# A change to a kernel

A Trainium2 kernel in raw Bass. Each change is traced through the code before it is run; then its result is given, and at the end why.

## The inputs

From the reference program:

~~~python
kernel_name = 'mk_prb_d1_jaxref_r4_77c3dc'
_drawn_inputs = setup_inputs
def setup_inputs(seed: int=0):
    np.random.seed(seed)
    _w = jnp.asarray
    def _L0_attn_setup():
        import jax, jax.numpy as jnp
        import numpy as np
        B, S, DIN, DIM = (1, 1024, 256, 256)
        NH, NKV = (16, 4)
        HD = DIM // NH
        GS = NH // NKV
        key = jax.random.key(seed)
        ks = jax.random.split(key, 5)
        def w(k, shape, fan_in):
            return jax.random.normal(k, shape, jnp.float32) * fan_in ** (-0.5)
        return {'x': jax.random.normal(ks[0], (B, S, DIN), jnp.float32), 'wq': w(ks[1], (DIM, DIN), DIN), 'wk': w(ks[2], (NKV * HD, DIN), DIN), 'wv': w(ks[3], (NKV * HD, DIN), DIN), 'wo': w(ks[4], (DIM, DIM), DIM)}
    _L0_attn_in = _L0_attn_setup()
    def _L0_ffn_setup():
        import jax, jax.numpy as jnp
        import numpy as np
        B, N, D = (4, 1024, 256)
        E, S, F = (16, 64, 512)
        DO = 256
        EPS = 1e-05
        def _layernorm(x, g, b):
            mu = jnp.mean(x, axis=-1, keepdims=True)
            var = jnp.mean(jnp.square(x - mu), axis=-1, keepdims=True)
            return (x - mu) * jax.lax.rsqrt(var + EPS) * g + b
        key = jax.random.key(seed)
        ks = jax.random.split(key, 8)
        d = {'x': jax.random.normal(ks[0], (B, N, D), dtype=jnp.float32), 'norm_g': jnp.ones((D,), jnp.float32), 'norm_b': jnp.zeros((D,), jnp.float32), 'slot_g': jnp.ones((D,), jnp.float32), 'slot_b': jnp.zeros((D,), jnp.float32), 'scale': jnp.ones((1,), jnp.float32), 'slot_embeds': jax.random.normal(ks[1], (E, S, D), jnp.float32) / np.sqrt(D), 'Wg': jax.random.normal(ks[2], (E, D, F), jnp.float32) * np.sqrt(2.0 / (D + F)), 'bg': jnp.zeros((E, F), jnp.float32), 'Wu': jax.random.normal(ks[3], (E, D, F), jnp.float32) * np.sqrt(2.0 / (D + F)), 'bu': jnp.zeros((E, F), jnp.float32), 'Wd': jax.random.normal(ks[4], (E, F, DO), jnp.float32) * np.sqrt(2.0 / (F + DO)), 'bd': jnp.zeros((E, DO), jnp.float32)}
        return d
    _L0_ffn_in = _L0_ffn_setup()
    _d = {'L0_attn_x': _L0_attn_in['x'], 'L0_attn_wq': _L0_attn_in['wq'], 'L0_attn_wk': _L0_attn_in['wk'], 'L0_attn_wv': _L0_attn_in['wv'], 'L0_attn_wo': _L0_attn_in['wo'], 'L0_ffn_norm_g': _L0_ffn_in['norm_g'], 'L0_ffn_norm_b': _L0_ffn_in['norm_b'], 'L0_ffn_slot_g': _L0_ffn_in['slot_g'], 'L0_ffn_slot_b': _L0_ffn_in['slot_b'], 'L0_ffn_scale': _L0_ffn_in['scale'], 'L0_ffn_slot_embeds': _L0_ffn_in['slot_embeds'], 'L0_ffn_Wg': _L0_ffn_in['Wg'], 'L0_ffn_bg': _L0_ffn_in['bg'], 'L0_ffn_Wu': _L0_ffn_in['Wu'], 'L0_ffn_bu': _L0_ffn_in['bu'], 'L0_ffn_Wd': _L0_ffn_in['Wd'], 'L0_ffn_bd': _L0_ffn_in['bd']}
    _x0 = _d['L0_attn_x']
    _d['L0_attn_x'] = jax.random.normal(jax.random.fold_in(jax.random.key(seed), 1), (4, 2048, 256), dtype=_x0.dtype)
    del _x0
    return _d
def setup_inputs(seed=0):
    import zlib
    import numpy as np
    out = dict(_drawn_inputs(seed))
    spreads = {'L0_ffn_norm_g': (1.0, 0.2),
     'L0_ffn_norm_b': (0.0, 0.1),
     'L0_ffn_slot_g': (1.0, 0.2),
     'L0_ffn_slot_b': (0.0, 0.1),
     'L0_ffn_bg': (0.0, 0.1),
     'L0_ffn_bu': (0.0, 0.1),
     'L0_ffn_bd': (0.0, 0.1)}
    factors = {}
    for name, (base, spread) in spreads.items():
        noise = np.random.default_rng([zlib.crc32(name.encode()), seed]).standard_normal(out[name].shape)
        drawn = base * np.exp(spread * noise) if base else spread * noise
        out[name] = jnp.asarray(drawn.astype(out[name].dtype))
    for name, factor in factors.items():
        out[name] = (out[name] * factor).astype(out[name].dtype)
    return out
~~~

## The kernel

This version passes the check below. Parts that the changes do not touch are left out, as marked.

~~~python
from contextlib import ExitStack
import concourse.bass as bass
from concourse import mybir
ALU = mybir.AluOpType
ACT = mybir.ActivationFunctionType
AX = mybir.AxisListType
F32 = mybir.dt.float32
BF16 = mybir.dt.bfloat16
F32R = mybir.dt.float32r
RMAX = bass.bass_isa.ReduceOp.max
P = 128
B, S, D = 4, 2048, 256
NH, NKV, HD = 16, 4, 16
GS = NH // NKV
E, SL, F = 16, 64, 512
NS = E * SL
DK = D // P
EPS = 1e-5
LOW = -3.0e38
TOK = B * S
CH = 512
TPC = CH // P
CPB = S // CH
# ... lines 24 to 32 stand in the diff
        self.nc, self.ctx, self.tag = nc, ctx, tag
    def sb(self, name, shape, dt=F32):
        return self.ctx.enter_context(self.nc.sbuf_tensor(f"{self.tag}_{name}", shape, dt))
    def ps(self, name, shape, dt=F32):
        return self.ctx.enter_context(self.nc.psum_tensor(f"{self.tag}_{name}", shape, dt))
    def sem(self, name):
        return self.ctx.enter_context(self.nc.semaphore(f"{self.tag}_{name}"))
def wait_apart(eng, sem, value, passed):
    eng.wait_ge(sem, value)
    eng.sem_inc(passed, 1)
def prepare(nc, w, io):
    with ExitStack() as ctx:
# ... lines 45 to 47 left out
        se = a.sb("se", [P, SB, D])
# ... lines 49 to 51 left out
        st, mv, rs = a.sb("st", [P, SB, 6]), a.sb("mv", [P, SB, 2]), a.sb("rs", [P, SB])
        bank = a.ps("bank", [P, 8, 512])
# ... lines 54 to 60 stand in the diff
                     w["wqT"][:, :, :].rearrange("p k n -> p (k n)"), P))
        jobs.append(([(wkv[:, k * P:(k + 1) * P], P, k * P) for k in range(DK)],
# ... lines 63 to 69 left out
        jobs.append(([(gb[:, :], 2 * DK, 0)], w["gbT"][:, :], P))
# ... lines 71 to 74 left out
        with nc.Block() as block:
            @block.sync
            def _(sp):
# ... lines 78 to 83 left out
                sp.dma_start(bgr[:], io["bg"]).then_inc(loaded, 16)
                sp.dma_start(bur[:], io["bu"]).then_inc(loaded, 16)
                for t, v in ((sg, "slot_g"), (sbb, "slot_b")):
                    for h in range(2):
                        sp.dma_start(t[:, h * P:(h + 1) * P],
                                     io[v][h * P:(h + 1) * P].partition_broadcast(P)).then_inc(loaded, 16)
                for i, v in enumerate(("norm_g", "norm_b")):
                    sp.dma_start(gb[i * DK:(i + 1) * DK, :],
                                 io[v].rearrange("(k p) -> k p", p=P)).then_inc(loaded, 16)
                sp.dma_start(sc[:], io["scale"].partition_broadcast(P)).then_inc(loaded, 16)
            @block.gpsimd
            def _(pool):
                nc.gpsimd.memset(w["power"][:], -0.5).then_inc(zeroed, 1)
                nc.gpsimd.memset(ident[:], 0.0).then_inc(zeroed, 1)
                pool.wait_ge(zeroed, 2)
# ... lines 99 to 113 stand in the diff
                n = 0
                def after(ins):
                    nonlocal n
                    ins.then_inc(step, 1)
                    n += 1
                dve.wait_ge(loaded, 16 * (NLOAD + 1))
                for t in range(SB):
                    after(nc.vector.bn_stats(st[:, t, :], se[:, t, :]))
                dve.wait_ge(step, n)
                for t in range(SB):
# ... lines 124 to 130 left out
                for t in range(SB):
                    after(nc.vector.tensor_tensor(se[:, t, :], se[:, t, :], sg[:], ALU.mult))
                dve.wait_ge(step, n)
                for t in range(SB):
                    after(nc.vector.tensor_tensor(se[:, t, :], se[:, t, :], sbb[:], ALU.add))
                dve.wait_ge(step, n)
                for t in range(SB):
                    nc.vector.tensor_scalar(se[:, t, :], se[:, t, :], sc[:, 0:1], None, ALU.mult).then_inc(scaled, 1)
                for i, (parts, dest, _) in enumerate(jobs):
                    dve.wait_ge(turned, i + 1)
# ... lines 141 to 149 stand in the diff
                        dve.wait_ge(high, i - 5)
                        k, h = divmod(i - 6, 2)
                        nc.vector.tensor_tensor(w["seTl"][:, k, h * 512:(h + 1) * 512], src, dest.bitcast(F32),
                                                ALU.subtract).then_inc(kept, 1)
                    else:
# ... lines 155 to 161 stand in the diff
                        pe.wait_ge(scaled, SB)
                    if i >= 8:
                        pe.wait_ge(kept, i - 7)
                    for src, rows, col in parts:
                        last = nc.tensor.transpose(bank[:, i % 8, col:col + rows], src, ident[0:rows, 0:rows])
                    last.then_inc(turned, 1)
def project(nc, w, io, scr):
    with ExitStack() as ctx:
        a = Alloc(nc, ctx, "proj")
        passed = a.sem("passed")
        x = a.sb("x", [P, 2, TPC, D])
        xn = a.sb("xn", [P, 2, TPC, D])
        y = a.sb("y", [P, 2, TPC, D])
# ... lines 175 to 182 stand in the diff
        yTp = a.ps("yTp", [P, DK, CH])
        pj = a.ps("pj", [P, 3, CH])
        vp = a.ps("vp", [P, TPC, 2 * 64])
        sem = a.sem
        x_in = [sem(f"x_in{q}") for q in range(2)]
        out = [sem(f"out{q}") for q in range(2)]
        st_done = [sem(f"st_done{r}") for r in range(2)]
        rs_ready = [sem(f"rs_ready{r}") for r in range(2)]
# ... lines 191 to 203 stand in the diff
        def steps(step, eng):
            step(0, 0, 0)
            step(1, 0, 1)
            with eng.Fori(1, NCH // 2 - 2) as j:
                for q in range(2):
                    step(2 * j + q, j, q)
            for i in range(NCH - 4, NCH):
                step(i, i // 2, i % 2)
        known = lambda i: isinstance(i, int)
        with nc.Block() as block:
            @block.sync
            def _(sp):
                for s, n in credits:
                    sp.sem_inc(s, n)
                for i in range(2):
                    sp.dma_start(x[:, i], io["x"][i]).then_inc(x_in[i], 16)
# ... lines 220 to 229 stand in the diff
                    sp.dma_start(scr["v_out"][i], v[:, q].rearrange("p g t c -> p (g t c)")).then_inc(out[q], 16)
                with sp.Fori(0, NCH // 2) as j:
                    for q in range(2):
                        chunk(2 * j + q, j, q)
                for q in range(2):
                    sp.wait_ge(out[q], 16 * NOUT * (NCH // 2 + 1))
            @block.vector
            def _(dve):
                nc.vector.memset(v[:], 0.0).then_inc(v_init, 1)
                dve.wait_ge(v_init, 1)
                nc.vector.memset(v[:, :, :, :, HD:HD + 1], 1.0).then_inc(v_ones, 1)
                def stats(r, i, j, q):
# ... lines 242 to 250 left out
                    wait_apart(dve, st_done[r], i * 2 * TPC + TPC, passed)
                    for t in range(TPC):
                        nc.vector.bn_aggr(mv[:, r, q, t, :], st[:, r, t, :]).then_inc(st_done[r], 1)
                def norm(r, i, j, q):
                    src, dst, ready = ((x, xn, xn_ready), (xn, y, y_ready))[r]
                    dve.wait_ge(st_done[r], i * 2 * TPC + 2 * TPC)
                    dve.wait_ge(rs_ready[r], i + 1)
                    if r == 1:
                        dve.wait_ge(out[q], 16 * NOUT * j + 16 * NOUT)
# ... lines 260 to 262 left out
                    for t in range(TPC):
                        nc.vector.tensor_scalar(dst[:, q, t], src[:, q, t], mv[:, r, q, t, 0:1],
# ... lines 265 to 275 stand in the diff
                    if not known(i) or i + 1 <= LAST:
                        norm(0, i + 1, j + q, 1 - q)
# ... lines 278 to 288 left out
            def _(pool):
                def roots(r, i, q):
                    wait_apart(pool, st_done[r], i * 2 * TPC + 2 * TPC, passed)
                    nc.gpsimd.tensor_scalar(rs[:, r, q], mv[:, r, q, :, 1], EPS, None, ALU.add).then_inc(eps_added[r], 1)
# ... lines 293 to 312 stand in the diff
                steps(step, pool)
            @block.scalar
            def _(act):
                act.wait_ge(v_ones, 1)
                def x_turned(i, j, q):
                    if not known(i) or i >= 2:
                        act.wait_ge(pj_ready, 3 * (i - 1))
                    for k in range(DK):
                        act.wait_ge(xT_ready, DK * i + k + 1)
                        nc.scalar.copy(xT[:, q, k, :], xTp[:, k, :]).then_inc(xT_kept, 1)
                    if not known(i) or i + 2 <= LAST:
                        act.wait_ge(xn_ready, i * TPC + 3 * TPC)
                        act.dma_start(x[:, q], io["x"][i + 2]).then_inc(x_in[q], 16)
                def values(i, q):
                    act.wait_ge(vp_ready, i + 2)
                    nc.scalar.copy(v[:, q, :, :, 0:HD],
                                   vp[:, :, 0:64].rearrange("p t (g d) -> p g t d", g=NKV)).then_inc(v_ready, 1)
                def step(i, j, q):
                    if not known(i) or i >= 1:
                        values(i - 1, 1 - q)
                    act.wait_ge(out[q], 16 * NOUT * j + 16 * NOUT)
                    for s in range(3):
                        r = rows(s)
                        act.wait_ge(pj_ready, 3 * i + s + 1)
# ... lines 337 to 349 stand in the diff
                                             scale=w["gbT"][:, k:k + 1],
                                             bias=w["gbT"][:, DK + k:DK + k + 1]).then_inc(yT_kept, 1)
# ... lines 352 to 355 left out
            def _(pe):
                def turn_x(i, q):
                    pe.wait_ge(xn_ready, i * TPC + 3 * TPC)
                    for k in range(DK):
                        pe.wait_ge(xT_kept, DK * i + k + 1)
                        for t in range(TPC):
                            last = nc.tensor.transpose(xTp[:, k, t * P:(t + 1) * P], xn[:, q, t, k * P:(k + 1) * P],
                                                       idn[:])
                        last.then_inc(xT_ready, 1)
                def turn_y(i, q):
                    pe.wait_ge(y_ready, i * TPC + TPC)
                    for k in range(DK):
                        pe.wait_ge(yT_kept, DK * i + k + 1)
                        for t in range(TPC):
                            last = nc.tensor.transpose(yTp[:, k, t * P:(t + 1) * P], y[:, q, t, k * P:(k + 1) * P],
                                                       idn[:])
                        last.then_inc(yT_ready, 1)
# ... lines 373 to 379 stand in the diff
                                                    stop=(k == DK - 1))
                        last.then_inc(pj_ready, 1)
                def turn_v(i):
                    pe.wait_ge(v_ready, i + 1)
                    wait_apart(pe, vT_ready, i + 1, passed)
                    for t in range(TPC):
                        last = nc.tensor.transpose(vp[:, t, 0:64], vT[:, t * P:(t + 1) * P], idn[0:64, 0:64])
                    last.then_inc(vp_ready, 1)
# ... lines 388 to 396 left out
                turn_v(LAST)
# ... lines 398 to 404 stand in the diff
    LEAD = 20
    STEPS = NU * NKV
    ROWS = GS * TPC
    last_max = {}
    for n, (c, h, t, j) in enumerate(MAXES):
        last_max[c] = n + 1
    diag = [u for u, (c, kb) in enumerate(UNITS) if kb >= TPC * c]
    ends = [u for u, (c, kb) in enumerate(UNITS) if kb == TPC * (c + 1) - 1]
# ... lines 413 to 427 stand in the diff
        sT = a.ps("sT", [P, GS, CH])
        mb = a.ps("mb", [P, NBANK, CH])
        acc = a.ps("acc", [P, CH])
        sem = a.sem
        loaded = [sem(f"loaded{g}") for g in range(NKV)]
        m_rows = [sem(f"m_rows{c}") for c in range(CPB)]
        c_out = [sem(f"c_out{c}") for c in range(CPB)]
        (ones_set, sT_ready, exp_done, mask_done, pv_done, mb_ready, mb_used, m_step, nm_ready,
         cT_ready, rz_ready) = (
# ... lines 437 to 443 stand in the diff
            lo, hi = MPS * (s + LEAD), MPS * (s + LEAD + 1) if s < STEPS else 0
            return [(g, c) for g in range(limit) for c in range(CPB) if lo < g * NM + last_max[c] <= hi]
# ... lines 446 to 449 left out
        NMC = NKV * CPB
        def run(step_fn, eng):
            for s in range(-LEAD, 0):
                step_fn(0, s, False, NKV)
# ... lines 454 to 469 left out
        batch_no = {limit: numbered(range(TAIL), True, limit) for limit in (NKV, NKV + 1)}
        PER_BATCH = len(batch_no[NKV + 1])
# ... lines 472 to 477 left out
        with nc.Block() as block:
            @block.sync
            def _(sp):
# ... lines 481 to 493 stand in the diff
                        if e[0] == "x":
                            continue
# ... lines 496 to 504 stand in the diff
                    if main and limit > NKV and s > 0 and s % NU == 0 and s <= STEPS:
                        g = s // NU - 1
                        sp.wait_ge(pv_done, b * STEPS + s + 4)
                        load(b + 1, g)
                run(step, sp)
                for c in range(CPB):
                    sp.wait_ge(c_out[c], 16 * (B * NKV + 1))
            @block.gpsimd
            def _(pool):
                def step(b, s, main, limit):
                    if main and s < STEPS and s % NU in diag:
                        u = s % NU
                        c, kb = UNITS[u]
                        off = (kb - TPC * c) * P
                        wait_apart(pool, exp_done, 2 * (b * STEPS + s) + 4, passed)
# ... lines 520 to 527 left out
            def _(act):
                def step(b, s, main, limit):
                    n = b * STEPS + s
                    if main and s < STEPS:
                        c, kb = UNITS[s % NU]
                        off = max(0, kb - TPC * c) * P
                        act.wait_ge(pv_done, n + 1)
                        for hf in range(2):
                            act.wait_ge(sT_ready, 2 * n + hf + 1)
                            nc.scalar.activation(pr[:, s % 4, 2 * hf:2 * hf + 2, off:CH],
                                                 sT[:, 2 * hf:2 * hf + 2, off:CH], ACT.Exp,
                                                 scale=float(HD) ** -0.5).then_inc(exp_done, 1)
                    if main:
                        for g, c in c_events(s, 1):
                            m = b * NMC + g * CPB + c
                            act.wait_ge(pv_done, b * STEPS + s - 1 + 5)
                            act.wait_ge(rz_ready, m + 1)
                            nc.scalar.copy(cT[:, c % 2, :], acc[:, :]).then_inc(cT_ready, 1)
                with act.Fori(0, B) as b:
                    for s in range(STEPS + 2):
# ... lines 548 to 557 stand in the diff
                        nc.vector.tensor_reduce(dst, mb[:, bank, :], AX.X, ALU.max).then_inc(mb_used, 1)
                    else:
# ... lines 560 to 566 stand in the diff
                    for e in entries(s, main, limit):
                        n, bank = place(b, s, limit, e)
                        if e[0] == "x":
                            take_max(e[1], n, bank)
                            continue
                        kind, g, c = e
# ... lines 573 to 580 stand in the diff
                            nc.vector.reciprocal(rz[:, :, :], ct[:, :, :, HD]).then_inc(rz_ready, 1)
                            dve.wait_ge(rz_ready, b * NMC + g * CPB + c + 3)
                            dve.wait_ge(c_out[c], 16 * (b * NKV + g) + 16)
                            nc.vector.tensor_tensor(cn[:, c].rearrange("p t (h d) -> p t h d", h=GS),
                                                    ct[:, :, :, 0:HD],
                                                    rz[:, :, :].unsqueeze(3).to_broadcast([P, TPC, GS, HD]),
                                                    ALU.mult).then_inc(mb_used, 1)
                    for g, c in m_events(s, limit):
                        n = b * NMC + g * CPB + c
                        last = entries(s, main, limit)[-1]
                        dve.wait_ge(mb_used, place(b, s, limit, last)[0] + 1 + NBANK)
# ... lines 592 to 604 stand in the diff
                        pe.wait_ge(mb_used, n + 1)
                        if e[0] == "x":
                            k = e[1]
# ... lines 608 to 622 stand in the diff
                            for t in range(TPC):
                                last = nc.tensor.transpose(mb[:, bank, t * P:(t + 1) * P],
                                                           cT[:, c % 2, t * P:(t + 1) * P], w["ident"][:])
                        last.then_inc(mb_ready, 1)
                def values(b, s):
                    c, kb = UNITS[s % NU]
                    g, n = s // NU, b * STEPS + s
                    off = max(0, kb - TPC * c) * P
                    pe.wait_ge(exp_done, 2 * n + 4)
                    if s % NU in diag:
                        pe.wait_ge(mask_done, b * len(diag) * NKV + g * len(diag) + diag.index(s % NU) + 1)
                    if kb == 0:
                        pe.wait_ge(cT_ready, b * NMC + g * CPB + c + 1)
                    for h in range(GS):
                        last = nc.tensor.matmul(acc[VW * h:VW * (h + 1), off:CH], v[:, g, kb, :],
                                                pr[:, s % 4, h, off:CH], start=(kb == 0),
                                                stop=(kb == TPC * (c + 1) - 1), skip_group_check=True)
                    last.then_inc(pv_done, 1)
                def step(b, s, main, limit):
                    todo = entries(s, main, limit)
                    tail = min(1, sum(e[0] == "x" for e in todo))
                    if main and s < STEPS:
                        c, kb = UNITS[s % NU]
                        g, n = s // NU, b * STEPS + s
                        off = max(0, kb - TPC * c) * P
                        if kb == 0:
# ... lines 649 to 657 stand in the diff
                    else:
                        fill(b, s, limit, todo[:len(todo) - tail])
# ... lines 660 to 663 left out
def dispatch(nc, w, scr):
    HB = SB // 2
    with ExitStack() as ctx:
        a = Alloc(nc, ctx, "dis")
        passed = a.sem("passed")
# ... lines 669 to 685 left out
        sem = a.sem
# ... lines 687 to 690 left out
        (ones_set, lp_ready, lg_ready, nr_ready, cm_done, ca_ready, e1_ready, d_ready, rz_ready, sl_ready, slT_ready, slT_kept) = (
            sem(n) for n in ("ones_set", "lp_ready", "lg_ready", "nr_ready", "cm_done", "ca_ready", "e1_ready",
                             "d_ready", "rz_ready", "sl_ready", "slT_ready",
                             "slT_kept"))
# ... lines 695 to 697 left out
        credits = [(dl_ready, TPB), (slT_kept, DK * SB), (ca_ready, 2), (e_out0, 16), (e_out1, 16),
                   (z_out, 16), (s_out, 16 * 2 * SB), (lg_ready, 2), (sub_p, TPB), (sub_v, TPB), (d_free, 2)]
        bank = lambda s: (lp if s < HB else dp)[:, s % HB, :]
        with nc.Block() as block:
# ... lines 702 to 739 left out
            def _(act):
                with act.Fori(0, B) as b:
# ... lines 742 to 755 left out
                    for n in range(2 * TPB + 1):
                        if n < 2 * TPB:
                            hf, t = divmod(n, TPB)
# ... lines 759 to 761 left out
                        if n > 0:
                            m = n - 1
                            hf, t = divmod(m, TPB)
# ... lines 765 to 778 left out
            def _(dve):
# ... lines 780 to 792 left out
                def low(b, m):
                    hf, t = divmod(m, TPB)
# ... lines 795 to 903 left out
def experts(nc, w, io, scr):
    FB = F // P
    RB = B * SL // P
    with ExitStack() as ctx:
        a = Alloc(nc, ctx, "exp")
        wg, wu = a.sb("wg", [P, 2, DK, F]), a.sb("wu", [P, 2, DK, F])
        wd = a.sb("wd", [P, 2, FB, D])
# ... lines 911 to 914 left out
        passed = a.sem("passed")
# ... lines 916 to 925 left out
        sem = a.sem
# ... lines 927 to 932 left out
        credits = [(gu_ready, 2), (gate_ready, FB), (h_ready, FB), (o_ready, 2), (eo_ready, 2 * RB),
                   (out[0], 16 * B), (out[1], 16 * B)]
        with nc.Block() as block:
# ... lines 936 to 1047 left out
            def _(pe):
# ... lines 1049 to 1063 left out
                def down(e, j, q):
# ... lines 1065 to 1067 left out
                    for r in range(RB):
                        for f in range(FB):
                            last = nc.tensor.matmul(op[:, q, r, :], h[:, q, f, r * P:(r + 1) * P], wd[:, q, f, :],
# ... lines 1071 to 1081 left out
def combine(nc, w, io, scr):
    NB = 4
    with ExitStack() as ctx:
# ... lines 1085 to 1094 left out
        part = a.sb("part", [P, 2, D])
# ... lines 1096 to 1098 left out
        sem = a.sem
# ... lines 1100 to 1107 left out
        credits = [(turned, NB), (e1l_kept, 2), (cl_kept, 2), (m_ready, 2), (o_ready, NB), (rz_ready, 1),
                   (out[0], 16), (out[1], 16)]
        H2 = TPB // 2
        with nc.Block() as block:
# ... lines 1112 to 1198 left out
            def _(pe):
                pe.wait_ge(wo_split, 1)
                with pe.Fori(0, B) as b:
                    for t in range(TPB + 1):
                        if t < TPB:
# ... lines 1204 to 1211 left out
                            for k in range(DK):
                                last = nc.tensor.transpose(tp[:, q, 2, k * P:(k + 1) * P], c[:, t % NB, k * P:(k + 1) * P],
                                                           w["ident"][:])
                            last.then_inc(turned, 1)
                        if t > 0:
# ... lines 1217 to 1228 left out
                            for s in range(SB):
                                for lhs, rhs in ((e1h, eoh), (e1h, eol), (e1l, eoh)):
                                    last = nc.tensor.matmul(mp[:, q, 0:D], lhs[:, q, s, :], rhs[:, b, s, :],
                                                            start=(s == 0 and rhs is eoh and lhs is e1h),
                                                            stop=(s == SB - 1 and lhs is e1l))
                            last.then_inc(m_ready, 1)
def block_kernel(nc, x, wq, wk, wv, wo, norm_g, norm_b, slot_g, slot_b, scale, slot_embeds,
# ... lines 1236 to 1243 stand in the diff
    c_d = dram("context", [B, S, D])
    e_d = dram("slot_exps", [B, TPB, P, NS])
    z_d = dram("slot_sums", [B, P, TPB])
    s_d = dram("slots", [E, P, DK, B * SL])
    o_d = dram("expert_out", [B, NS, D])
# ... lines 1249 to 1254 left out
        "Wg": Wg.rearrange("e (k p) f -> e p k f", p=P), "Wu": Wu.rearrange("e (k p) f -> e p k f", p=P),
        "Wd": Wd.rearrange("e (k p) o -> e p k o", p=P),
# ... lines 1257 to 1263 stand in the diff
        "v_in": v_d.rearrange("(b c) p g x -> b p g c x", b=B),
        "y": y_d, "y_in": y_d.rearrange("(b c) p t d -> b c p t d", b=B),
# ... lines 1266 to 1272 left out
        "eo_in": o_d.rearrange("b (s p) d -> b p s d", p=P),
    }
# ... lines 1275 to 1285 stand in the diff
        attend(nc, w, scr)
        dispatch(nc, w, scr)
        experts(nc, w, io, scr)
        combine(nc, w, io, scr)
# ... lines 1290 to 1292 left out
_OUTS = [((B, S, D), 'float32')]
# ... lines 1294 to 1304 left out
    for i, (shape, dtype) in enumerate(_OUTS):
# ... lines 1306 to 1311 left out
~~~

## The check

Each version is built for the chip and then run in the instruction-level simulator with its race detector on. The run must end, and the outputs must be finite and agree with the reference within bounds. A version can fail by a data race, a semaphore race, a deadlock, NaN or inf, wrong values, a read of memory that it has not written, or a refusal by the build. The simulator fills memory that was never written with NaN and refuses most reads of bytes that still belong to an earlier tile. The race detector takes semaphore waits and drains, with what follows from them, as order. Queue order serves between TensorE's matmuls and transposes, except in the row-tile case below; on another engine it does not order a compute instruction's write after an earlier compute instruction's read, whatever the distance. It also counts as data races, when nothing orders them, two engines on one PSUM bank and 32-partition quadrant, reads included; two matmuls from different row tiles of one tiling mode into one bank and quadrant; and two Pool instructions in which different Q7 cores both read or both write the same 16 partitions, the cores being counted from each operand's start partition. A wait on an engine's compute instruction covers its earlier compute instructions. Most reads of SBUF or PSUM bytes last written under another tensor's name are refused, padding included.

## Change 1, to the kernel above

~~~diff
--- before.py
+++ after.py
@@ -24,9 +24,12 @@
 NCH = TOK // CH
 TPB = S // P
 SB = NS // P
-Q_PART = (0, 0, 1, 1, 0, 2)
-K_PART = (0, 1, 0, 1, 2, 0)
+Q_PART = (0, 0, 1)
+K_PART = (0, 1, 0)
 KR = HD * len(Q_PART)
+RG = 64
+NRG = P // RG
+HL = GS // NRG
 VW = 32
 class Alloc:
     def __init__(self, nc, ctx, tag):
@@ -54,7 +57,7 @@
         loaded, zeroed, made = a.sem("loaded"), a.sem("zeroed"), a.sem("made")
         rooted, high = a.sem("rooted"), a.sem("high")
         step, scaled, turned, kept = a.sem("step"), a.sem("scaled"), a.sem("turned"), a.sem("kept")
-        ident, identb = w["ident"], w["identb"]
+        ident = w["ident"]
         NLOAD = 13
         jobs = []
         jobs.append(([(wq[:, m, k * P:(k + 1) * P], P, (k * DK + m) * P) for k in range(DK) for m in range(DK)],
@@ -99,15 +102,14 @@
                 nc.gpsimd.affine_select(out=ident[:], in_=ident[:], compare_op=ALU.not_equal, fill=1.0, base=0,
                                         pattern=[[-1, P]], channel_multiplier=1).then_inc(made, 1)
                 nc.gpsimd.memset(w["causal"][:], 0.0).then_inc(zeroed, 1)
-                pool.wait_ge(zeroed, 3)
+                nc.gpsimd.memset(w["ones"][:].bitcast(F32), 1.0).then_inc(zeroed, 1)
+                pool.wait_ge(zeroed, 4)
                 tri = w["causal"][:, CH - P:CH]
                 nc.gpsimd.affine_select(out=tri, in_=tri, compare_op=ALU.is_ge, fill=LOW, base=0,
                                         pattern=[[-1, P]], channel_multiplier=1).then_inc(made, 1)
-                pool.wait_ge(made, 1)
-                nc.gpsimd.tensor_copy(identb[:], ident[:]).then_inc(made, 1)
                 pool.wait_ge(step, 2 * SB)
                 nc.gpsimd.tensor_scalar(rs[:], mv[:, :, 1], EPS, None, ALU.add).then_inc(made, 1)
-                pool.wait_ge(made, 4)
+                pool.wait_ge(made, 3)
                 nc.gpsimd.tensor_tensor(rs[:], rs[:], w["power"][:], ALU.pow).then_inc(rooted, 1)
             @block.vector
             def _(dve):
@@ -141,9 +143,11 @@
                     src = bank[:, i % 8, 0:dest.shape[1]]
                     if i == 0:
                         for k in range(DK):
-                            ins = nc.vector.tensor_copy(
-                                w["wqT"][:, k, :].rearrange("p (g d h) -> p g h d", g=NKV, h=GS),
-                                bank[:, 0, k * D:(k + 1) * D].rearrange("p (g h d) -> p g h d", g=NKV, h=GS))
+                            for r in range(NRG):
+                                ins = nc.vector.tensor_copy(
+                                    w["wqT"][:, k, :].rearrange("p (g d r e) -> p r g e d", g=NKV, d=HD, r=NRG)[:, r],
+                                    bank[:, 0, k * D:(k + 1) * D].rearrange("p (g e r d) -> p r g e d", g=NKV, r=NRG,
+                                                                            d=HD)[:, r])
                         ins.then_inc(kept, 1)
                     elif i >= 6:
                         nc.vector.tensor_copy(dest, src).then_inc(high, 1)
@@ -155,7 +159,7 @@
                         nc.vector.tensor_copy(dest, src).then_inc(kept, 1)
             @block.tensor
             def _(pe):
-                pe.wait_ge(made, 3)
+                pe.wait_ge(made, 2)
                 pe.wait_ge(loaded, 16 * (NLOAD + 1))
                 for i, (parts, dest, _) in enumerate(jobs):
                     if i == 6:
@@ -175,8 +179,7 @@
         st, mv, rs = a.sb("st", [P, 2, TPC, 6]), a.sb("mv", [P, 2, 2, TPC, 2]), a.sb("rs", [P, 2, 2, TPC])
         xT = a.sb("xT", [P, 2, DK, CH])
         yT = a.sb("yT", [P, 2, DK, CH])
-        part = a.sb("part", [P, 2, 3, 3, CH], BF16)
-        rest = a.sb("rest", [P, 3, CH])
+        part = a.sb("part", [P, 2, 3, 2, CH], F32R)
         vT = a.sb("vT", [64, CH])
         v = a.sb("v", [P, 2, NKV, TPC, VW])
         xTp = a.ps("xTp", [P, DK, CH])
@@ -191,13 +194,11 @@
         eps_added = [sem(f"eps_added{r}") for r in range(2)]
         xn_ready, y_ready = sem("xn_ready"), sem("y_ready")
         xT_ready, xT_kept, yT_ready, yT_kept = (sem(n) for n in ("xT_ready", "xT_kept", "yT_ready", "yT_kept"))
-        pj_ready, p1_ready, rest_ready, p2_ready, p3_ready = (
-            sem(n) for n in ("pj_ready", "p1_ready", "rest_ready", "p2_ready", "p3_ready"))
+        pj_ready, high_ready, low_ready = (sem(n) for n in ("pj_ready", "high_ready", "low_ready"))
         vT_ready, vp_ready, v_ready, v_ones, v_init = (sem(n) for n in ("vT_ready", "vp_ready", "v_ready", "v_ones", "v_init"))
         NOUT = 6
         LAST = NCH - 1
-        credits = [(xn_ready, 2 * TPC), (xT_kept, DK), (yT_kept, DK), (rest_ready, 3),
-                   (p3_ready, 3), (v_ready, 1), (vp_ready, 1), (out[0], 16 * NOUT), (out[1], 16 * NOUT),
+        credits = [(xn_ready, 2 * TPC), (xT_kept, DK), (yT_kept, DK), (low_ready, 3), (v_ready, 1), (vp_ready, 1), (out[0], 16 * NOUT), (out[1], 16 * NOUT),
                    (yT_ready, 2 * DK)]
         idn = w["ident"]
         rows = lambda s: slice(64, 128) if s == 2 else slice(0, 128)
@@ -220,10 +221,10 @@
                 def chunk(i, j, q):
                     sp.wait_ge(y_ready, i * TPC + TPC)
                     sp.dma_start(scr["y"][i], y[:, q]).then_inc(out[q], 16)
-                    wait_apart(sp, p3_ready, 3 * i + 6, passed)
+                    wait_apart(sp, low_ready, 3 * i + 6, passed)
                     for m in range(2):
-                        sp.dma_start(scr["q_out"][i, m], part[:, q, m]).then_inc(out[q], 16)
-                    sp.dma_start(scr["k_out"][i], part[64:128, q, 2]).then_inc(out[q], 16)
+                        sp.dma_start(scr["q_out"][i, m], part[:, q, m].bitcast(F32)).then_inc(out[q], 16)
+                    sp.dma_start(scr["k_out"][i], part[64:128, q, 2].bitcast(F32)).then_inc(out[q], 16)
                     sp.wait_ge(yT_kept, DK * i + 2 * DK)
                     sp.dma_start(scr["yT_out"][i], yT[:, q]).then_inc(out[q], 16)
                     sp.wait_ge(v_ready, i + 2)
@@ -265,11 +266,10 @@
                                                 rs[:, r, q, t:t + 1], ALU.subtract, ALU.mult).then_inc(ready, 1)
                 def splits(i, q):
                     for s in range(3):
-                        dve.wait_ge(p1_ready, 3 * i + s + 1)
-                        dve.wait_ge(p3_ready, 3 * i + s + 1)
+                        dve.wait_ge(high_ready, 3 * i + s + 1)
                         r = rows(s)
-                        nc.vector.tensor_tensor(rest[r, s, :], pj[r, s, :], part[r, q, s, 0, :],
-                                                ALU.subtract).then_inc(rest_ready, 1)
+                        nc.vector.tensor_tensor(part[r, q, s, 1, :], pj[r, s, :], part[r, q, s, 0, :].bitcast(F32),
+                                                ALU.subtract).then_inc(low_ready, 1)
                 def step(i, j, q):
                     if not known(i) or i + 2 <= LAST:
                         stats(0, i + 2, j + 1, q)
@@ -293,20 +293,11 @@
                     pool.wait_ge(eps_added[r], i + 1)
                     nc.gpsimd.tensor_tensor(rs[:, r, q], rs[:, r, q], w["power"][:, 0:TPC],
                                             ALU.pow).then_inc(rs_ready[r], 1)
-                def thirds(i, q):
-                    for s in range(3):
-                        pool.wait_ge(p2_ready, 3 * i + s + 1)
-                        pool.wait_ge(p3_ready, 3 * i + s + 3)
-                        r = rows(s)
-                        nc.gpsimd.tensor_tensor(part[r, q, s, 2, :], rest[r, s, :], part[r, q, s, 1, :],
-                                                ALU.subtract).then_inc(p3_ready, 1)
-                    pool.wait_ge(p3_ready, 3 * i + 6)
                 def step(i, j, q):
                     if not known(i) or i + 2 <= LAST:
                         roots(0, i + 2, q)
                     if not known(i) or i + 1 <= LAST:
                         roots(1, i + 1, 1 - q)
-                    thirds(i, q)
                 roots(0, 0, 0)
                 roots(0, 1, 1)
                 roots(1, 0, 0)
@@ -337,13 +328,9 @@
                         if s == 2:
                             act.wait_ge(vp_ready, i + 1)
                             nc.scalar.copy(vT[:, :], pj[0:64, 2, :]).then_inc(vT_ready, 1)
-                        nc.scalar.copy(part[r, q, s, 0, :], pj[r, s, :]).then_inc(p1_ready, 1)
+                        nc.scalar.copy(part[r, q, s, 0, :], pj[r, s, :]).then_inc(high_ready, 1)
                     if not known(i) or i + 1 <= LAST:
                         x_turned(i + 1, j + q, 1 - q)
-                    for s in range(3):
-                        r = rows(s)
-                        act.wait_ge(rest_ready, 3 * i + 3 + s + 1)
-                        nc.scalar.copy(part[r, q, s, 1, :], rest[r, s, :]).then_inc(p2_ready, 1)
                     for k in range(DK):
                         act.wait_ge(yT_ready, DK * (i + 2) + k + 1)
                         nc.scalar.activation(yT[:, q, k, :], yTp[:, k, :], ACT.Identity,
@@ -373,7 +360,7 @@
                 def products(i, q):
                     pe.wait_ge(xT_kept, DK * i + 2 * DK)
                     for s in range(3):
-                        pe.wait_ge(rest_ready, 3 * i + s + 1)
+                        pe.wait_ge(low_ready, 3 * i + s + 1)
                         for k in range(DK):
                             lhsT = w["wqT"][:, k, s * P:(s + 1) * P] if s < 2 else w["wkvT"][:, k, :]
                             last = nc.tensor.matmul(pj[:, s, :], lhsT, xT[:, q, k, :], start=(k == 0),
@@ -398,7 +385,7 @@
 def attend(nc, w, scr):
     UNITS = [(c, kb) for c in range(CPB) for kb in range(TPC * (c + 1))]
     NU = len(UNITS)
-    MAXES = [(c, h, t, j) for c in range(CPB) for h in range(GS) for t in range(TPC) for j in range(c + 1)]
+    MAXES = [(c, h, t, j) for c in range(CPB) for t in range(TPC) for j in range(c + 1) for h in range(GS)]
     NM = len(MAXES)
     MPS = NM // NU
     NBANK = 3
@@ -413,15 +400,15 @@
     with ExitStack() as ctx:
         a = Alloc(nc, ctx, "att")
         passed = a.sem("passed")
-        qs = a.sb("qs", [KR + 2, NKV, CPB, GS * CH], BF16)
-        ks = a.sb("ks", [KR + 2, NKV, S], BF16)
+        qs = a.sb("qs", [RG + KR + 2, NKV, CPB, HL * CH], F32R)
+        ks = a.sb("ks", [RG + KR + 2, NKV, S], F32R)
         v = a.sb("v", [P, NKV, TPB, VW])
         pr = a.sb("pr", [P, 4, GS, CH])
         junk = a.sb("junk", [P, 2, CH], BF16)
         mx = a.sb("mx", [P, 2, ROWS, CPB])
         nm = a.sb("nm", [P, ROWS])
-        nml = a.sb("nml", [P, 2, ROWS], BF16)
-        mrow = a.sb("mrow", [2 * ROWS, CPB, P], BF16)
+        nml = a.sb("nml", [P, NRG, 2, HL * TPC], F32R)
+        mrow = a.sb("mrow", [2 * ROWS, CPB, P], F32R)
         cT = a.sb("cT", [P, 2, CH])
         rz = a.sb("rz", [P, TPC, GS])
         cn = a.sb("cn", [P, CPB, TPC, GS * HD])
@@ -437,7 +424,7 @@
             sem(n) for n in ("ones_set", "sT_ready", "exp_done", "mask_done", "pv_done", "mb_ready",
                              "mb_used", "m_step", "nm_ready", "cT_ready",
                              "rz_ready"))
-        NLD = 2 * len(Q_PART) + 1
+        NLD = NRG * (len(Q_PART) + len(K_PART)) + 1
         credits = [(exp_done, 2), (pv_done, 4), (mb_used, NBANK), (cT_ready, 1), (rz_ready, 2)] + \
                   [(s, 32) for s in m_rows] + [(s, 16) for s in c_out]
         def m_events(s, limit):
@@ -481,13 +468,20 @@
                 for s, n in credits:
                     sp.sem_inc(s, n)
                 def load(b, g):
-                    for j in range(len(Q_PART)):
-                        r = slice(HD * j, HD * (j + 1))
-                        sp.dma_start(qs[r, g], scr["q_in"][b, Q_PART[j], g]).then_inc(loaded[g], 16)
-                        sp.dma_start(ks[r, g], scr["k_in"][b, K_PART[j], g]).then_inc(loaded[g], 16)
+                    for rg in range(NRG):
+                        for j in range(len(Q_PART)):
+                            r = slice(RG * rg + HD * j, RG * rg + HD * (j + 1))
+                            sp.dma_start(qs[r, g].bitcast(F32), scr["q_in"][b, Q_PART[j], g, rg]).then_inc(loaded[g], 16)
+                            sp.dma_start(ks[r, g].bitcast(F32), scr["k_in"][b, K_PART[j], g]).then_inc(loaded[g], 16)
                     sp.dma_start(v[:, g].rearrange("p (c t) w -> p c (t w)", c=CPB),
                                  scr["v_in"][b, :, g]).then_inc(loaded[g], 16)
-                for g in range(NKV):
+                load(0, 0)
+                for rg in range(NRG):
+                    for hl in range(2):
+                        row = RG * rg + KR + hl
+                        sp.dma_start(ks[row:row + 1].rearrange("o g s -> o (g s)").bitcast(F32),
+                                     w["ones"][:].bitcast(F32)).then_inc(ones_set, 16)
+                for g in range(1, NKV):
                     load(0, g)
                 def step(b, s, main, limit):
                     for e in entries(s, main, limit):
@@ -496,9 +490,10 @@
                         kind, g, c = e
                         sp.wait_ge(mb_used, place(b, s, limit, e)[0] + 1 + NBANK)
                         if kind == "m":
-                            for hl in range(2):
-                                sp.dma_start(qs[KR + hl:KR + hl + 1, g % NKV, c, :],
-                                             mrow[hl * ROWS:(hl + 1) * ROWS, c, :]).then_inc(m_rows[c], 16)
+                            for rg in range(NRG):
+                                row = RG * rg + KR
+                                sp.dma_start(qs[row:row + 2, g % NKV, c, :].bitcast(F32),
+                                             mrow[rg * ROWS:(rg + 1) * ROWS, c, :].bitcast(F32)).then_inc(m_rows[c], 16)
                         else:
                             sp.dma_start(scr["ctx_out"][b, c, :, :, g * GS * HD:(g + 1) * GS * HD],
                                          cn[:, c]).then_inc(c_out[c], 16)
@@ -548,10 +543,9 @@
                         step(b, s, True, NKV)
             @block.vector
             def _(dve):
-                nc.vector.memset(ks[KR:KR + 2, :, :], 1.0).then_inc(ones_set, 1)
                 def take_max(k, n, bank):
                     c, h, t, j = MAXES[k % NM]
-                    r = h * TPC + t
+                    r = (h % NRG * HL + h // NRG) * TPC + t
                     dst = mx[:, c % 2, r, j:j + 1]
                     if j < c:
                         dve.wait_ge(mb_ready, n + 1)
@@ -560,7 +554,7 @@
                         wd = (t + 1) * P
                         dve.wait_ge(mb_used, n + NBANK - 1)
                         wait_apart(dve, mb_ready, n + 1, passed)
-                        nc.vector.tensor_tensor_reduce(junk[:, t % 2, 0:wd], mb[:, bank, 0:wd],
+                        nc.vector.tensor_tensor_reduce(junk[:, h % 2, 0:wd], mb[:, bank, 0:wd],
                                                        w["causal"][:, CH - wd:CH], 1.0, LOW, ALU.add, ALU.max,
                                                        dst).then_inc(mb_used, 1)
                 def step(b, s, main, limit):
@@ -573,8 +567,7 @@
                         dve.wait_ge(mb_ready, n + 1)
                         if kind == "m":
                             dve.wait_ge(m_rows[c], 32 * (b * NKV + g) + 32)
-                            nc.vector.tensor_copy(mrow[:, c, :],
-                                                  mb[0:2 * ROWS, bank, 0:P // 2].bitcast(BF16)).then_inc(mb_used, 1)
+                            nc.vector.tensor_copy(mrow[:, c, :], mb[0:2 * ROWS, bank, 0:P]).then_inc(mb_used, 1)
                         else:
                             ct = mb[:, bank, :].rearrange("p (t h w) -> p t h w", t=TPC, h=GS)
                             dve.wait_ge(mb_used, n + NBANK)
@@ -592,13 +585,15 @@
                         nc.vector.tensor_reduce(nm[:], mx[:, c % 2, :, 0:c + 1], AX.X, ALU.max,
                                                 negate=True).then_inc(m_step, 1)
                         dve.wait_ge(m_step, 2 * n + 1)
-                        nc.vector.tensor_copy(nml[:, 0, :], nm[:]).then_inc(m_step, 1)
+                        by_group = nm[:].rearrange("p (r x) -> p r x", r=NRG)
+                        nc.vector.tensor_copy(nml[:, :, 0, :], by_group).then_inc(m_step, 1)
                         dve.wait_ge(m_step, 2 * n + 2)
-                        nc.vector.tensor_tensor(nml[:, 1, :], nm[:], nml[:, 0, :], ALU.subtract).then_inc(nm_ready, 1)
+                        nc.vector.tensor_tensor(nml[:, :, 1, :], by_group, nml[:, :, 0, :].bitcast(F32),
+                                                ALU.subtract).then_inc(nm_ready, 1)
                 run(step, dve)
             @block.tensor
             def _(pe):
-                pe.wait_ge(ones_set, 1)
+                pe.wait_ge(ones_set, 16 * 2 * NRG)
                 def fill(b, s, limit, todo):
                     for e in todo:
                         n, bank = place(b, s, limit, e)
@@ -608,15 +603,17 @@
                             g, (c, h, t, j) = k // NM, MAXES[k % NM]
                             if k % NM == 0:
                                 pe.wait_ge(loaded[g % NKV], 16 * NLD * (b + g // NKV) + 16 * NLD)
-                            q0 = h * CH + t * P
+                            r = slice(RG * (h % NRG), RG * (h % NRG) + KR)
+                            q0 = h // NRG * CH + t * P
                             wd = CH if j < c else (t + 1) * P
-                            last = nc.tensor.matmul(mb[:, bank, 0:wd], qs[0:KR, g % NKV, c, q0:q0 + P],
-                                                    ks[0:KR, g % NKV, j * CH:j * CH + wd], start=True, stop=True)
+                            last = nc.tensor.matmul(mb[:, bank, 0:wd], qs[r, g % NKV, c, q0:q0 + P],
+                                                    ks[r, g % NKV, j * CH:j * CH + wd], start=True, stop=True)
                         elif e[0] == "m":
                             _, g, c = e
                             pe.wait_ge(nm_ready, b * NMC + g * CPB + c + 1)
-                            last = nc.tensor.transpose(mb[0:2 * ROWS, bank, 0:P // 2].bitcast(BF16),
-                                                       nml[:, :, :].rearrange("p a r -> p (a r)"), w["identb"][:])
+                            last = nc.tensor.transpose(mb[0:2 * ROWS, bank, 0:P],
+                                                       nml[:].rearrange("p r a x -> p (r a x)").bitcast(F32),
+                                                       w["ident"][:])
                         else:
                             _, g, c = e
                             pe.wait_ge(cT_ready, b * NMC + g * CPB + c + 2)
@@ -649,9 +646,10 @@
                             pe.wait_ge(m_rows[c], 32 * (b * NKV + g) + 64)
                         for hf in range(2):
                             pe.wait_ge(exp_done, 2 * n + hf + 1)
-                            for h in (2 * hf, 2 * hf + 1):
-                                last = nc.tensor.matmul(sT[:, h, off:CH], ks[:, g, kb * P:(kb + 1) * P],
-                                                        qs[:, g, c, h * CH + off:(h + 1) * CH], start=True, stop=True)
+                            for rg in ((0, 1), (1, 0))[hf]:
+                                r = slice(RG * rg, RG * rg + KR + 2)
+                                last = nc.tensor.matmul(sT[:, NRG * hf + rg, off:CH], ks[r, g, kb * P:(kb + 1) * P],
+                                                        qs[r, g, c, hf * CH + off:(hf + 1) * CH], start=True, stop=True)
                             last.then_inc(sT_ready, 1)
                             fill(b, s, limit, todo[hf:hf + 1])
                         fill(b, s, limit, todo[2:len(todo) - tail])
@@ -1236,8 +1234,8 @@
                  Wg, bg, Wu, bu, Wd, bd, out):
     def dram(name, shape, dt=F32):
         return nc.dram_tensor(name, shape, dt, kind="Internal").ap()
-    q_d = dram("q_parts", [3, NCH, D, CH], BF16)
-    k_d = dram("k_parts", [3, NKV * HD, TOK], BF16)
+    q_d = dram("q_parts", [2, NCH, D, CH])
+    k_d = dram("k_parts", [2, NKV * HD, TOK])
     v_d = dram("v_rows", [NCH, P, NKV, TPC * VW])
     y_d = dram("y_rows", [NCH, P, TPC, D])
     yT_d = dram("y_cols", [NCH, P, DK, CH])
@@ -1257,7 +1255,7 @@
     }
     scr = {
         "q_out": q_d.rearrange("a i (m p) t -> i m p a t", p=P),
-        "q_in": q_d.rearrange("a (b c) (g d h) t -> b a g d c (h t)", g=NKV, h=GS, b=B),
+        "q_in": q_d.rearrange("a (b c) (g d r e) t -> b a g r d c (e t)", g=NKV, d=HD, r=NRG, b=B),
         "k_out": k_d.rearrange("a p (i t) -> i p a t", t=CH),
         "k_in": k_d.rearrange("a (g d) (b s) -> b a g d s", g=NKV, b=B),
         "v_out": v_d.rearrange("i p g x -> i p (g x)"),
@@ -1275,11 +1273,11 @@
     with ExitStack() as ctx:
         a = Alloc(nc, ctx, "w")
         w = {
-            "ident": a.sb("ident", [P, P]), "identb": a.sb("identb", [P, P], BF16), "causal": a.sb("causal", [P, CH]),
+            "ident": a.sb("ident", [P, P]), "causal": a.sb("causal", [P, CH]),
             "wqT": a.sb("wqT", [P, DK, D]), "wkvT": a.sb("wkvT", [P, DK, P]), "woT": a.sb("woT", [P, DK, D]),
             "seTh": a.sb("seTh", [P, DK, NS], F32R), "seTl": a.sb("seTl", [P, DK, NS], F32R),
             "bgT": a.sb("bgT", [P, F // P, E]), "buT": a.sb("buT", [P, F // P, E]),
-            "power": a.sb("power", [P, SB]), "gbT": a.sb("gbT", [P, 2 * DK]),
+            "ones": a.sb("ones", [P, NKV * S // P], F32R), "power": a.sb("power", [P, SB]), "gbT": a.sb("gbT", [P, 2 * DK]),
         }
         prepare(nc, w, io)
         project(nc, w, io, scr)
~~~

### Trace

1. Hunks in order.
 - Constants: three products (`KR` = 48), `RG` = 64, `NRG` = 2, `HL` = 2.
 - `prepare`: `identb` dropped, `w["ones"]` set on Pool, `made` thresholds lowered by one, `wqT` head order changed.
 - `project`: `part` becomes two F32R parts; `rest` and Pool's `thirds` go; `low_ready` replaces `rest_ready` and `p3_ready`.
 - `attend`: `MAXES` reordered; `qs`, `ks`, `nml`, `mrow` become F32R, `qs` and `ks` in two 64-row groups; ones rows arrive by DMA; score matmuls use row tiles 0 and 64.
 - DRAM: `q_d` and `k_d` become two F32 parts, and `q_in` is split by `r`.

2. Prepare counts. Pool increments `zeroed` for power, ident, causal and ones: 4, matching `pool.wait_ge(zeroed, 4)`. `made` counts ident 1, tri 2, eps add 3. PE waits 2 and the pow waits 3. All come from Pool. `ones` is written whole (64 columns on 128 partitions) and its completion is waited for inside this block, before `attend`. These counts close.

3. Does the head order agree end to end? `wqT` columns become (g d r e), taken from source columns (g e r d), so head h = 2e + r. Each copy is [128, 4, 2, 16]: partition plus three free dims. `kept` rises once, on the last of four copies, and a wait on it covers the earlier ones. In `q_in`, e has stride 512 and t has 512 elements, so `(e t)` merges into 1024; the result is [16, 4, 1024], equal to `qs[r, g]`. `take_max` uses r = h%2 and e = h//2, and `sT` is indexed `NRG * hf + rg` = 2e + r. The order agrees throughout.

4. Projection, iteration 0. Credits give `low_ready` 3, so PE passes 1, 2, 3 and fills `pj`. ACT copies high; DVE waits `high_ready` 1, 2, 3 and writes low, bringing `low_ready` to 6. SP waits 6, then stores. At i=1 PE waits 4, 5, 6: low of chunk 0 in that slot is done. A middle trip i=7 gives PE 22..24, SP 27; the last, i=15, gives 46..48 and 51. ACT's earlier `vT` read of `pj` precedes its high copy, which DVE waits for, so PE is ordered after both readers and the two engines do not share the bank at once.

5. Can low overwrite `part` while its store runs? ACT waits `out[q]` at 96j + 96 before the high copy, and DVE follows `high_ready`, so low inherits that order. The six stores still match `NOUT` = 6. For s=2 only partitions 64..127 are written, and only those are stored. Closed by the ACT wait.

6. Removed waits. Pool loses `p2_ready` and `p3_ready`; its `rs` write at chunk i+2 still waits for `st_done` of that chunk, issued on DVE after the norm of chunk i in the printed `r=0` path. The `r=1` call order is in left-out lines. `norm` waits `rs_ready` before later work on that slot. ACT loses only waits for the deleted `rest`; its `yT` write keeps the `out[q]` wait made earlier in the step.

7. Loads. One `load` issues 2·3·2 + 1 = 13 DMAs; `NLD` = 2·(3+3)+1 = 13. `ones_set` gets four DMAs of 16 = 64, and PE waits 16·2·2 = 64. Each ones DMA writes one row of 4·2048 = 8192 elements from 128·64 = 8192. The rows are 48, 49, 112, 113; loads cover 0..47 and 64..111, so later batches leave the ones alone. Scores read 50 rows from 0 or 64 and maxima read 48: the gaps 50..63 are never read.

8. Negative maxima. `nm` is ordered (rg, e, t): 8 columns per group. `nml` flattens to rg·16 + part·8 + x, and the F32 transpose gives 32 rows by 128 columns. For rg=1, `mrow[16:32]` holds 2048 elements; destination `qs[112:114]` is 2·1024. Row 112 takes the eight high rows and row 113 the eight low rows, column x·128 + p, as the matmul expects. Two DMAs still give `m_rows` 32, so the waits at +32 and +64 keep their meaning.

9. Could that DMA mis-address? Source [16,128] and destination [2,1024] have different shapes. Each side as written steps partitions in its leading dim only. The Trainium skill's DMA page warns about a later dim that steps partitions; a common reshaping to 2·8·128 would create that on the source. The code writes no such pattern, but the builder's treatment is not printed, so a residue of risk stays here. The old transfer, [16,128] into [1,2048], shows that unequal shapes are accepted.

10. Row tiles and banks. hf=0 writes banks 0 (tile 0) and 1 (tile 64); hf=1 writes 3 (tile 64) and 2 (tile 0). The next unit uses the same tile per bank, after `exp_done`. For maxima, entry n and n−3 share an `mb` bank and may be from different row tiles: n=0 is h=0, tile 0; n=3 is h=3, tile 64. `pe.wait_ge(mb_used, n + 1)` with three credits requires DVE to have consumed n−3. The Trainium skill's PSUM page forbids different row tiles in one bank at once; this wait separates them.

11. `junk[:, h % 2]`: with h innermost, entries h=0 and h=2 share a slot at distance 2. DVE waits `mb_used` ≥ n+2; less 3 credits, entries through n−2 are done. At c=0 the next t has h=0, two entries after h=2. The write order holds. `mx` distinguishes r and j, and `last_max[c]` is still the end of c's block (16, 48, 96, 160), so the reduce sees complete rows.

12. Precision: high plus low F32R parts with hi·hi, hi·lo and lo·hi omit only lo·lo. The F32R rounding on write matches the `seTh`/`seTl` idiom. DMAs bitcast both sides to F32, so no cast is requested of HWDGE; bits already rounded by ACT or DVE arrive, and 1.0 is exact. F32R operands of K=50 start at 0 or 64, which the tensor engine's 32-aligned row strips allow. Whether the builder asks for an F32R producer behind a DMA, the Trainium skill does not say.

13. Space in `attend`: `qs` 65536, `ks` 32768, `pr` 32768, `v` 8192, the rest about 13 KiB, plus about 24.3 KiB of weights: about 173 KiB of 208. `project` swaps 18432+6144 for 24576 bytes. Remaining `identb` uses in left-out lines cannot be inspected.

14. Forecast: no count, layout or bank breaks. The riskiest new access is the alternating row tiles in `mb`, closed by `pe.wait_ge(mb_used, n + 1)`. What remains is builder acceptance of the F32-bitcast DMAs into F32R operands and of the two-row `mrow` transfer. A pass is the likelier result.

Verdict before the run: it passes the check (chance of passing: 77 in 100).

### Result

The version passed the check. It also gave the right result on a Trainium2 chip.

## Why change 1 passed

A near version failed with a data race:

~~~text
RaceCondition: Single-core race (core 0)
WRITE(att_junk) without proper synchronization with prior op WRITE(att_junk) which is DVE instruction #500, but this WRITE is only synchronized with DVE instructions through #499.
Prior Instruction I-4850 : DVE TENSOR_TENSOR_REDUCE_ADD_MAX out=[dt.bfloat16@att_junk_set:[[1024, 128], [1, 128]], dt.float32@att_mx_set:[[128, 128], [1, 1]]] in=[dt.float32@att_mb_set:[[1536, 128], [1, 128]], dt.float32@w_causal_set+384:[[512, 128], [1, 128]], -300000000000000000000000000000000000000, 1] isa_opcode=174 verify=True op_name=TENSOR_TENSOR_REDUCE_ADD_MAX rd1_en=True subdim=0 shape=CustomDveShape.TTSS imm2=0.0 row=1 perf_max=0 stateful=False 
[cut]
~~~

From that version to this one:

~~~diff
--- before.py
+++ after.py
@@ -555,5 +555,5 @@
                         dve.wait_ge(mb_used, n + NBANK - 1)
                         wait_apart(dve, mb_ready, n + 1, passed)
-                        nc.vector.tensor_tensor_reduce(junk[:, t % 2, 0:wd], mb[:, bank, 0:wd],
+                        nc.vector.tensor_tensor_reduce(junk[:, h % 2, 0:wd], mb[:, bank, 0:wd],
                                                        w["causal"][:, CH - wd:CH], 1.0, LOW, ALU.add, ALU.max,
                                                        dst).then_inc(mb_used, 1)
~~~

The place that breaks most easily is the scratch output `junk` in `take_max`. The change reorders `MAXES` so that `for h in range(GS)` is innermost. Four consecutive causal entries (j equal to c) then share one t.

The code decides how close two writes to one slot may be. `dve.wait_ge(mb_used, n + NBANK - 1)` waits for n + 2. Three of those counts are credits, so n − 1 entries are complete: entries up to n − 2. Entry n − 1 is not covered. By the check's rule, queue order does not stand in for that wait on this engine.

With `junk[:, h % 2, 0:wd]`, h = 0, 1, 2, 3 take slots 0, 1, 0, 1. Reuse comes at distance 2, which the wait covers. The step to the next t goes from h = 3 to h = 0, slot 1 to slot 0, so it is safe too.

The near version kept `t % 2`. Neighbouring entries with the same t then wrote the same slot at distance 1. Its message says this: a write to `att_junk` follows DVE instruction #500 but is synchronized only through #499. The prior write is 128 columns wide with causal offset 384, which is t = 0. The message does not print the second instruction; it is likely the next h. In the kernel before the change, h stood outside t, so neighbouring causal entries differed in t and `t % 2` alternated.

The trace in hindsight. Step 11 decided it: it found the distance of 2 and set it against `mb_used`, exactly what the near version lacks. The result settles the doubts of steps 9, 12 and 13: the build accepts the `mrow` transfer from 16 rows into 2, and the F32 bitcasts around F32R operands, no needed `identb` use remains, and the outputs are right, on the chip too. Step 14 ranked the row tiles in `mb` as the riskiest access; the near version's run points to `junk`, while no run shows the row-tile wait removed (not run). Step 6 rested partly on left-out lines for the second norm, and step 10 on the left-out `place` for its bank numbers.

To carry over. When a change reorders a loop that feeds a rotating scratch buffer, recount the distance between writes to one slot under the new order and compare it with the distance that the existing semaphore wait covers, even when nobody reads the scratch.
